# A change to a kernel

A Trainium2 kernel in raw Bass. Each change is traced through the code before it is run; then its result is given, and at the end why.

## The inputs

From the reference program:

~~~python
kernel_name = 'mk_xattn_seq_d2_seqx_r4_72e423'
~~~

The reference program's inputs, by name, type and shape:

~~~text
x: float32 [1, 2048, 256]
ctx_1024: float32 [1, 1601, 256]
L0_xattn_in_proj_w: float32 [768, 256]
L0_xattn_in_proj_b: float32 [768]
L0_xattn_out_proj_w: float32 [256, 256]
L0_xattn_out_proj_b: float32 [256]
L0_xattn_cq_w: float32 [256, 256]
L0_xattn_cq_b: float32 [256]
L0_xattn_ck_w: float32 [256, 256]
L0_xattn_ck_b: float32 [256]
L0_xattn_cv_w: float32 [256, 256]
L0_xattn_cv_b: float32 [256]
L0_xattn_co_w: float32 [256, 256]
L0_xattn_co_b: float32 [256]
L0_xattn_ff1_w: float32 [1024, 256]
L0_xattn_ff1_b: float32 [1024]
L0_xattn_ff2_w: float32 [256, 1024]
L0_xattn_ff2_b: float32 [256]
L0_xattn_ln1_g: float32 [256]
L0_xattn_ln1_b: float32 [256]
L0_xattn_ln2_g: float32 [256]
L0_xattn_ln2_b: float32 [256]
L0_xattn_ln3_g: float32 [256]
L0_xattn_ln3_b: float32 [256]
L1_xattn_attn_qkv_w: float32 [256, 768]
L1_xattn_attn_qkv_b: float32 [768]
L1_xattn_attn_proj_w: float32 [256, 256]
L1_xattn_attn_proj_b: float32 [256]
L1_xattn_crs_qkv_w: float32 [256, 768]
L1_xattn_crs_qkv_b: float32 [768]
L1_xattn_crs_proj_w: float32 [256, 256]
L1_xattn_crs_proj_b: float32 [256]
L1_xattn_mlp_fc1_w: float32 [256, 1024]
L1_xattn_mlp_fc1_b: float32 [1024]
L1_xattn_mlp_fc2_w: float32 [1024, 256]
L1_xattn_mlp_fc2_b: float32 [256]
L1_xattn_ada_w: float32 [256, 2304]
L1_xattn_ada_b: float32 [2304]
~~~

## The kernel

This version passes the check below. Parts that the changes do not touch are left out, as marked.

~~~python
import concourse.bass as bass
from concourse import mybir
from contextlib import ExitStack
FP32 = mybir.dt.float32
BF16 = mybir.dt.bfloat16
ALU = mybir.AluOpType
ACT = mybir.ActivationFunctionType
AX = mybir.AxisListType
ds = bass.ds
P = 128
S = 2048
D = 256
KC = D // P
T = S // P
BLK = 512
NBLK = S // BLK
TB = BLK // P
SC = 1601
H = 16
DK = D // H
HG = 4
G = H // HG
GW = HG * DK
# ... lines 24 to 30 left out
class Attention:
    def __init__(self, name, stages, queries, keys):
        self.name = name
        self.J = stages
        self.NQ = queries
        self.NK = keys
        self.NB = queries // BLK
        self.U = stages * self.NB
        self.KT = (keys + P - 1) // P
        self.KW = [min(P, keys - P * k) for k in range(self.KT)]
        self.NKB = (keys + BLK - 1) // BLK
        self.KBW = [min(BLK, keys - BLK * k) for k in range(self.NKB)]
        self.NI = HG * TB
        self.NARROW = self.KBW[-1] * TB <= BLK
        self.FULL = self.NKB - self.NARROW
        self.NS = TB * self.FULL + self.NARROW
        self.NA = HG * self.NS
        self.EV = 2 * self.KT
        self.M_STEP = self.KT - 1
        self.AHEAD = 3
        self.L = self.NA * self.AHEAD // self.KT
        self.VC = 4
        self.NVC = (self.KT + self.VC - 1) // self.VC
def build(nc, x, ctxT, w, out):
    ctx = ExitStack()
    with ctx:
        def sb(name, shape, dt=FP32, stack=ctx):
            return stack.enter_context(nc.sbuf_tensor(name, shape, dt))
        def lasting_sem(name):
            return ctx.enter_context(nc.semaphore(name))
        class Stage:
            last = None
            def __init__(self):
                self.stack = ExitStack()
                self.sems = []
                self.before = Stage.last
                Stage.last = self
            def sem(self, name):
                self.sems.append(self.stack.enter_context(nc.semaphore(name)))
                return self.sems[-1]
            def clear_before(self, pool):
                for s in self.before.sems if self.before else ():
                    pool.sem_clear(s)
            def end(self):
                if self.before:
                    self.before.stack.close()
        def dram(name, shape, dt=FP32):
            return nc.dram_tensor(name, shape, dt, kind="Internal").ap()
        xs = sb("xs", [P, T, D])
        hT = sb("hT", [P, KC, S])
        cT = sb("cT", [P, KC, SC])
# ... lines 82 to 84 left out
        wq = sb("wq", [P, KC, 3 * D])
        wo = sb("wo", [P, KC, D])
        wcq = sb("wcq", [P, KC, 3 * D])
        wco = sb("wco", [P, KC, D])
        cols = sb("cols", [P, w["cols"].shape[1]])
        rows = sb("rows", [P, w["rows"].shape[0], D])
        shift = sb("shift", [P, 12, 2])
        gate = sb("gate", [P, 2, 3, D])
        gbias = sb("gbias", [P, 2, 3, D])
        eps = sb("eps", [P, 2])
        O = sb("O", [P, BLK])
        sums = sb("sums", [P, DK])
# ... lines 97 to 103 stand in the diff
        attn = [Attention("a0", G, S, S), Attention("a1", G, S, SC),
                Attention("a2", 2 * G, S // 2, S // 2), Attention("a3", 2 * G, S // 2, S // 2)]
        q_dram = [dram(f"q_parts{a.name}", [a.J, GW, 3, a.NQ], BF16) for a in attn]
        k_dram = [dram(f"k_parts{a.name}", [a.J, GW, 3, a.NK], BF16) for a in attn]
        ld = {n: lasting_sem("ld_" + n) for n in ("x0", "x1", "x2", "x3", "ctx", "cols", "rows", "wq", "wo", "wcq", "wco", "wf1", "wf2", "ada",
                                          "wq2", "wo2", "wcq2", "wco2", "wf12", "wf22")}
        s_id = lasting_sem("identities_made")
        def chunked(ap):
            return ap.rearrange("(c p) n -> p c n", p=P)
        stage = Stage()
        with nc.Block() as blk:
            @blk.sync
            def _(eng):
                eng.dma_start(cols[:, :], w["cols"]).then_inc(ld["cols"], 16)
                for b in range(NBLK):
                    eng.dma_start(xs[:, b * TB:(b + 1) * TB, :], x.rearrange("(t p) d -> p t d", p=P)[:, b * TB:(b + 1) * TB, :])\
# ... lines 120 to 126 stand in the diff
                eng.dma_start(wco[:, :, :], chunked(w["co"])).then_inc(ld["wco"], 16)
            @blk.scalar
            def _(eng):
                eng.dma_start(wq[:, :, :], chunked(w["in_proj"])).then_inc(ld["wq"], 16)
            @blk.gpsimd
            def _(eng):
                eng.memset(ident[:, :], 0.0).then_inc(s_id, 1)
                eng.memset(identb[:, :], 0.0).then_inc(s_id, 1)
                eng.memset(zero[:, :], 0.0).then_inc(s_id, 1)
                eng.memset(eps[:, 0:1], 1e-5).then_inc(s_id, 1)
                eng.memset(eps[:, 1:2], 1e-6).then_inc(s_id, 1)
                eng.wait_ge(s_id, 2)
                for m in (ident, identb):
# ... lines 140 to 207 stand in the diff
            s_stat, s_var, s_std, s_rstd = (sem(n + tag) for n in ("bn_stats_done", "variance_done", "std_done", "rstd_done"))
            s_h, s_tp, s_ev = (sem(n + tag) for n in ("normed_ready", "transposed_ready", "transposed_moved"))
            s_pj, s_pjfree = sem("projected_ready" + tag), sem("projection_bank_free" + tag)
            s_y, s_yfree, s_g, s_x, s_b = (sem(n + tag) for n in ("token_major_ready", "token_major_bank_free", "gated",
                                                                  "residual_done", "bias_added"))
            OUT = attended is not None
            with ExitStack() as tmp:
                st = sb("st" + tag, [P, T, 6], FP32, tmp)
                mv = sb("mv" + tag, [P, T, 2], FP32, tmp)
                std = sb("std" + tag, [P, T], FP32, tmp)
                rstd = sb("rstd" + tag, [P, T], FP32, tmp)
                h = sb("h" + tag, [P, T, D], FP32, tmp)
                gated_y = sb("gated_y" + tag, [P, 2, 2, D], FP32, tmp)
                src = xs
                if OUT:
                    wt, wload, bias, gk, tail = attended
                    if mid:
                        src = sb("xmid" + tag, [P, T, D], FP32, tmp)
                NPART = 8
                if projected is not None:
                    jobs_of = projected
                    jobs = [(i, job) for i in sorted(jobs_of) for job in jobs_of[i]]
                    parts = sb("parts" + tag, [P, NPART, 3, BLK], BF16, tmp)
                    rest = sb("rest" + tag, [P, NPART, BLK], FP32, tmp)
                    s_q1, s_q2, s_q3 = (sem(n + tag) for n in ("part1_done", "part2_done", "part3_done"))
                    s_stored = [sem(f"parts_stored{i}" + tag) for i in range(NPART)]
                else:
                    fcol, func, mgate, (w1, w2), (s_w1, s_w2), final = mlp
                    wf1 = sb("wf1" + tag, [P, KC, F], FP32, tmp)
                    wf2 = sb("wf2" + tag, [P, FC, D], FP32, tmp)
                    hid = sb("hid" + tag, [P, FC, BLK], FP32, tmp)
                    s_hid, s_xb, s_out = (sem(n + tag) for n in ("hidden_ready", "mlp_bias_added", "stored"))
                blk = tmp.enter_context(nc.Block())
                def here(b):
                    return 0 <= b < NBLK
                def t_event(b, kc):
# ... lines 244 to 271 left out
                def project_heads(eng, b):
                    if b == NBLK - 1:
                        tail.wait(eng)
# ... lines 275 to 280 left out
                def _(eng):
                    eng.wait_ge(s_id, 7)
                    waited = set()
                    if OUT:
                        eng.wait_ge(ld[wload], 16)
                    if mlp is not None:
                        eng.wait_ge(ld[s_w1], 16)
                        eng.wait_ge(ld[s_w2], 16)
                    n = 0
                    for i in range(0, NBLK + 3):
# ... lines 291 to 295 left out
                        if here(b):
                            eng.wait_ge(s_ev, t_event(b, KC - 1) + 1)
                        if projected is not None:
                            for job in jobs_of.get(i, ()):
                                for name, value in job[2]:
                                    if name not in waited:
                                        waited.add(name)
                                        eng.wait_ge(ld[name], value)
# ... lines 304 to 323 left out
                def move_transposed(eng, b):
                    half = b // (NBLK // 2)
                    for kc in range(KC):
                        n = t_event(b, kc)
                        eng.wait_ge(s_tp, n + 1)
                        eng.activation(hT[:, kc, b * BLK:(b + 1) * BLK], ps[:, n % 3, :], ACT.Identity,
                                       bias=shift_at(kc, half), scale=scale_at(kc, half)).then_inc(s_ev, 1)
                @blk.scalar
                def _(eng):
                    eng.wait_ge(ld["cols"], 16)
                    eng.wait_ge(s_id, 7)
                    n = 0
                    for i in range(0, NBLK + 3):
                        if here(i - 1):
                            a, z = (i - 1) * TB, i * TB
                            eng.wait_ge(s_var, z)
                            eng.activation(std[:, a:z], mv[:, a:z, 1], ACT.Sqrt, bias=eps[:, e:e + 1]).then_inc(s_std, 1)
                        if here(i - 2):
                            move_transposed(eng, i - 2)
                        if projected is not None:
                            for job in jobs_of.get(i, ()):
                                _, _, _, col, _, _, nt = job
                                buf = n % NPART
                                if n >= NPART:
                                    eng.wait_ge(s_stored[buf], 16 * (n // NPART))
                                eng.wait_ge(s_pj, n + 1)
                                eng.activation(parts[:, buf, 0, 0:nt], ps[:, bank(n), 0:nt], ACT.Identity,
                                               bias=cols[:, col:col + 1]).then_inc(s_q1, 1)
                                n += 1
                        elif here(i - 3):
                            b = i - 3
                            for f in range(FC):
                                if f == 0 and b >= 1:
                                    eng.wait_ge(s_y, y_event(b - 1, True, 1) + 1)
                                eng.wait_ge(s_pj, n + 1)
                                eng.activation(hid[:, f, :], ps[:, bank(n), :], func,
                                               bias=cols[:, fcol + f:fcol + f + 1]).then_inc(s_hid, 1)
                                n += 1
                def add_product(eng, b, j, n, into, g):
# ... lines 363 to 366 left out
                    if g is None:
                        eng.tensor_tensor(v, p, v, ALU.add).then_inc(s_yfree, 1)
                    else:
                        if n >= 2:
                            eng.wait_ge(s_x, n - 1)
                        eng.tensor_tensor(gated_y[:, n % 2, :, :], p, g.to_broadcast([P, 2, D]), ALU.mult).then_inc(s_yfree, 1)
                        eng.wait_ge(s_yfree, n + 1)
                        eng.tensor_tensor(v, v, gated_y[:, n % 2, :, :], ALU.add).then_inc(s_x, 1)
                @blk.vector
                def _(eng):
                    eng.wait_ge(ld["cols"], 16)
                    n = 0
                    for i in range(0, NBLK + 3):
                        b = i - 1
                        if here(b):
                            eng.wait_ge(ld[f"x{b}"], 16)
# ... lines 383 to 398 left out
                            for t in range(b * TB, (b + 1) * TB):
                                eng.tensor_scalar(h[:, t, :], src[:, t, :], mv[:, t, 0:1], rstd[:, t:t + 1],
                                                  ALU.subtract, ALU.mult).then_inc(s_h, 1)
                        if projected is not None:
                            for job in jobs_of.get(i, ()):
                                _, _, _, col, _, _, nt = job
# ... lines 405 to 408 left out
                                eng.scalar_tensor_tensor(out=rest[:, buf, 0:nt], in0=ps[:, bank(n), 0:nt],
                                                         scalar=cols[:, col:col + 1], in1=parts[:, buf, 0, 0:nt],
                                                         op0=ALU.add, op1=ALU.subtract).then_inc(s_pjfree, 1)
# ... lines 412 to 420 left out
                def _(eng):
                    if not OUT:
                        stage.clear_before(eng)
                    if OUT:
                        eng.wait_ge(ld["rows"], 16)
                        for b in range(NBLK):
                            eng.wait_ge(ld[f"x{b}"], 16)
                            t0, t1 = b * TB, (b + 1) * TB
                            eng.tensor_tensor(src[:, t0:t1, :], xs[:, t0:t1, :], bias(b // 2).to_broadcast([P, TB, D]),
                                              ALU.add).then_inc(s_b, 1)
                        eng.wait_ge(s_b, NBLK)
                        tail.divide(eng)
                        tail.wait(eng)
                    if projected is not None:
                        for i, job in enumerate(job for _, job in jobs):
                            nt, buf = job[6], i % NPART
                            eng.wait_ge(s_q2, i + 1)
                            if i >= NPART:
                                eng.wait_ge(s_stored[buf], 16 * (i // NPART))
                            eng.tensor_tensor(parts[:, buf, 2, 0:nt], rest[:, buf, 0:nt], parts[:, buf, 1, 0:nt],
                                              ALU.subtract).then_inc(s_q3, 1)
                    else:
                        for b in range(NBLK):
                            t0, t1 = b * TB, (b + 1) * TB
                            r = gbias[:, b // 2, 2:3, :] if mgate else rows[:, ROW["ff2_b"]:ROW["ff2_b"] + 1, :]
                            eng.wait_ge(s_h, t1)
                            eng.tensor_tensor(xs[:, t0:t1, :], xs[:, t0:t1, :], r.to_broadcast([P, TB, D]),
                                              ALU.add).then_inc(s_xb, 1)
                    if OUT:
                        stage.clear_before(eng)
                @blk.sync
                def _(eng):
                    if projected is None:
                        eng.dma_start(wf1[:, :, :], chunked(w1)).then_inc(ld[s_w1], 16)
                        eng.dma_start(wf2[:, :, :], chunked(w2)).then_inc(ld[s_w2], 16)
                    if OUT:
                        tail.pack(eng)
                    if projected is not None:
                        stored = [0] * NPART
                        for i, job in enumerate(job for _, job in jobs):
                            _, _, _, _, dst, (_, t0), nt = job
                            buf = i % NPART
                            eng.wait_ge(s_q3, i + 1)
                            eng.dma_start(dst[:, :, t0:t0 + nt], parts[:, buf, :, 0:nt]).then_inc(s_stored[buf], 16)
                            stored[buf] += 16
                        for buf in range(NPART):
                            eng.wait_ge(s_stored[buf], stored[buf])
                    elif final:
                        for n in range(2 * NBLK):
                            eng.wait_ge(s_x, y_event(n // 2, True, n % 2) + 1)
                            eng.dma_start(out.rearrange("(t p) d -> p t d", p=P)[:, 2 * n:2 * n + 2, :],
                                          xs[:, 2 * n:2 * n + 2, :]).then_inc(s_out, 16)
                        eng.wait_ge(s_out, 16 * 2 * NBLK)
            stage.end()
# ... lines 475 to 481 stand in the diff
            s_qk, s_v, s_ones = sem("qk_loaded" + tag), sem("values_ready" + tag), sem("ones_ready" + tag)
            s_a, s_max, s_nm, s_m = (sem(n + tag) for n in ("search_done", "search_bank_free", "maxima_done", "max_parts"))
            s_flip, s_rows, s_laid = sem("maxima_flipped" + tag), sem("max_rows_moved" + tag), sem("max_rows_laid" + tag)
            s_sc, s_ex, s_pv = sem("scores_ready" + tag), sem("exp_done" + tag), sem("pv_done" + tag)
            s_warm = sem("table_loaded" + tag)
            s_vp, s_vb = sem("values_projected" + tag), sem("values_biased" + tag)
            v_src, v_w, v_bias, v_swap = valued
            v_tiles = a.KT * (2 if a.J > G else 1)
            s_bounce, s_spread = sem("inverses_in_dram" + tag), sem("inverses_spread" + tag)
            s_acc, s_pack, s_inv, s_att = (sem(n + tag) for n in ("accumulator_moved", "heads_packed", "sums_inverted", "heads_divided"))
            PV0 = 2
            MC = 5
            with ExitStack() as tmp:
                Q = sb("Q" + tag, [P, 2, HG, a.NQ], BF16, tmp)
                K = sb("K" + tag, [P, 2, HG, a.NK], BF16, tmp)
                V = sb("V" + tag, [P, a.KT, HG // 2, 4 * DK], FP32, tmp)
                NE = 2 + a.KT % 2
                E = sb("E" + tag, [P, NE, HG, BLK], FP32, tmp)
                mx = sb("mx" + tag, [P, a.NI, a.NKB], FP32, tmp)
                nm = sb("nm" + tag, [P, a.NI], FP32, tmp)
                nr = sb("nr" + tag, [P, 2, a.NI], FP32, tmp)
                mp = sb("mp" + tag, [P, KM, a.NI], BF16, tmp)
                mrow = sb("mrow" + tag, [KM * HG, BLK], BF16, tmp)
                PAIR = [(slice(DK, 3 * DK), 0), (slice(5 * DK, 7 * DK), 2 * DK)]
                SUMS = [(slice(0, 1), 0), (slice(4 * DK - 1, 4 * DK + 1), P // HG), (slice(P - 1, P), 3 * P // HG)]
                PACK = 16 * (len(PAIR) + len(SUMS))
                inv_dram = dram("inverses" + tag, [HG, BLK])
                def heads_at(i, par, b):
# ... lines 510 to 515 stand in the diff
                searches = a.KT - a.AHEAD
                FLIP = a.L // 3
                INVERT = a.L + (a.NA - a.L) * 4 // searches
                PART_AT = (0, 0, 1, 1, 2)
                def later(v, n):
# ... lines 521 to 532 left out
                def find_max(eng, v, k):
# ... lines 534 to 537 left out
                    for i, qt in enumerate(range(TB) if narrow else (n // a.FULL,)):
                        last = eng.matmul(ps[:, bank(place(v, k)), i * a.KBW[kb]:(i + 1) * a.KBW[kb]],
# ... lines 540 to 543 left out
                def pack(eng, u, i, par, b):
# ... lines 545 to 549 left out
                    for rows_, to in PAIR:
                        eng.dma_start(hT[p0 + to:p0 + to + 2 * DK, ds(c, 1), ds(t0, BLK)].rearrange("p a t -> p (a t)"),
# ... lines 552 to 562 left out
                def divide(eng, w, i, par, b, laid=None):
                    p0, c, t0 = heads_at(i, par, b)
                    at = hT[p0:p0 + GW, ds(c, 1), ds(t0, BLK)].rearrange("p a t -> p (a t)")
                    eng.wait_ge(s_spread, 16 * (w + 1))
                    if laid is not None:
                        eng.wait_ge(s_v, a.NVC * laid)
                    if later(w, 1):
                        eng.wait_ge(s_att, w)
                    eng.tensor_tensor(at, at, inverse[p0:p0 + GW, :], ALU.mult).then_inc(s_att, 1)
                @blk.sync
                def _(eng):
                    def load(j, par):
                        for r in range(len(Q_PARTS)):
                            for buf, src, part in ((Q, qd, Q_PARTS[r]), (K, kd, K_PARTS[r])):
                                eng.dma_start(buf[DK * r:DK * (r + 1), par, :, :].rearrange("p a h t -> p (a h) t"),
                                              src[j, :, part, :].rearrange("a (h f) t -> f (a h) t", f=DK)).then_inc(s_qk, 16)
                    def loaded(j):
                        return 16 * 2 * len(Q_PARTS) * (j + 1)
                    def stage_pair(i, last=False):
                        for par in range(2):
                            for b in range(a.NB):
                                j = 2 * i + par
                                if b == a.NB - 1 and not last:
                                    eng.wait_ge(s_sc, (j + 1) * a.NB * a.EV)
                                    eng.wait_ge(s_qk, loaded(j + 1))
                                    load(ds(j + 2, 1), ds(par, 1))
# ... lines 589 to 594 stand in the diff
                    for dst, src, s in loads:
                        eng.dma_start(dst[:, :, :], chunked(src)).then_inc(ld[s], 16)
                    eng.wait_ge(s_vb, v_tiles)
                    stage_pair(0)
                    if a.J > G:
                        with eng.Fori(1, a.J // 2 - 1) as i:
                            stage_pair(i)
                    stage_pair(a.J // 2 - 1, last=True)
                @blk.gpsimd
                def _(eng):
                    stage.clear_before(eng)
                    eng.memset(V[:, :, :, :], 1.0).then_inc(s_ones, 1)
                    eng.wait_ge(s_ones, 1)
                    eng.memset(K[KQ:KQ + KM, :, :, :], 1.0).then_inc(s_ones, 1)
                    eng.wait_ge(s_ones, 2)
                    def values(c, base):
                        k0, k1 = c * a.VC, min((c + 1) * a.VC, a.KT)
                        full = [k for k in range(k0, k1) if a.KW[k] == P]
                        for lo, n, wd in ((k0, len(full), P), (k0 + len(full), k1 - k0 - len(full), a.KW[-1])):
                            if n:
                                last = eng.tensor_copy(V[0:wd, lo:lo + n, :, DK:3 * DK],
                                                       v_all[0:wd, ds(base + lo, n), :].rearrange("p k (h f) -> p k h f", h=2))
                        last.then_inc(s_v, 1)
# ... lines 618 to 623 stand in the diff
                            for b in range(a.NB):
                                u = j * a.NB + b
                                ahead = b == a.NB - 1 and not (last and par == 1)
                                if ahead:
                                    if later(u, 1):
                                        eng.wait_ge(s_att, u)
                                    for c in range(a.NVC):
                                        eng.wait_ge(s_pv, PV0 + u * a.KT + min((c + 1) * a.VC, a.KT))
                                        values(c, (j + 1) * a.KT)
                                if not (last and par == 1 and b == a.NB - 1):
                                    divide(eng, u, i, par, b, j + 1 + ahead)
                    with eng.Fori(0, a.J // 2 - 1) as i:
                        stage_pair(i)
                    stage_pair(a.J // 2 - 1, last=True)
                def v_width(tt):
                    return a.KW[tt % a.KT]
                @blk.tensor
                def _(eng):
                    def project_values():
                        for tt in range(v_tiles):
                            nt = v_width(tt)
                            if tt >= 4:
                                eng.wait_ge(s_vb, tt - 3)
                            for kc in range(KC):
                                last = eng.matmul(ps[0:nt, tt % 4, 0:D], v_src[:, kc, tt * P:tt * P + nt],
                                                  v_w[:, kc, 2 * D:3 * D], start=(kc == 0), stop=(kc == KC - 1))
# ... lines 650 to 680 left out
                    def weigh(u, s, event, first):
# ... lines 682 to 684 left out
                        if s % a.VC == 0:
                            eng.wait_ge(s_v, (u // a.NB) * a.NVC + s // a.VC + 1)
                        for h in range(HG):
                            last = eng.matmul(ps[32 * h:32 * h + 32, 4, :], V[0:a.KW[s], s, h // 2, h % 2 * 32:h % 2 * 32 + 32], E[0:a.KW[s], ebuf(s), h, :],
# ... lines 689 to 717 left out
                            before = n
                            n += 2
                    LOADED = 16 * 2 * len(Q_PARTS)
                    eng.sem_inc(s_pv, PV0)
# ... lines 722 to 732 stand in the diff
                        unit(2 * i)
                        unit(2 * i + 1)
                    unit(a.U - 2, left=1)
                    unit(a.U - 1, left=0)
                    weigh(a.U - 1, a.KT - 1, a.U * a.EV - 2, False)
                @blk.scalar
                def _(eng):
                    def expose(u, s, event):
                        for p in range(2):
# ... lines 742 to 744 left out
                            eng.activation(E[0:a.KW[s], ebuf(s), 2 * p:2 * p + 2, :], ps[0:a.KW[s], 2 * p:2 * p + 2, :],
                                           ACT.Exp, scale=SCALE).then_inc(s_ex, 1)
                    def take_rows(u, last=False):
# ... lines 748 to 750 left out
                        eng.activation(mrow[:, :], ps[0:KM * HG, bank(0 if last else FLIP), :], ACT.Copy).then_inc(s_rows, 1)
# ... lines 752 to 756 left out
                    def move_out(u):
# ... lines 758 to 760 left out
                        eng.activation(O[:, :], ps[:, 4, :], ACT.Copy).then_inc(s_acc, 1)
                    def unit(u, left=2):
                        n = u * a.EV
                        for s in range(a.KT):
                            if s == a.M_STEP and left >= 1:
                                lay_rows(u + 1)
                            expose(u, s, n)
                            n += 2
                            if s == 0 and later(u, 1):
# ... lines 770 to 775 stand in the diff
                    unit(0)
                    unit(1)
                    with eng.Fori(1, a.U // 2 - 1) as i:
                        unit(2 * i)
# ... lines 780 to 783 left out
                @blk.vector
                def _(eng):
                    def reduce(v, k):
# ... lines 787 to 789 left out
                        if n >= TB * a.FULL:
                            i, kb = h * TB, a.FULL
                            of, to = ps[:, bank(r), 0:TB * a.KBW[kb]].rearrange("p (t k) -> p t k", t=TB), mx[:, i:i + TB, kb]
                        else:
                            i, kb = h * TB + n // a.FULL, n % a.FULL
                            of, to = ps[:, bank(r), 0:a.KBW[kb]], mx[:, i, kb:kb + 1]
# ... lines 796 to 820 left out
                    for tt in range(v_tiles):
                        nt = v_width(tt)
                        eng.wait_ge(s_vp, tt + 1)
                        eng.tensor_tensor(v_place(a, tt, nt, v_swap), ps[0:nt, tt % 4, 0:D].rearrange("p (g f) -> p g f", g=G),
                                          rows[0:nt, v_bias, :].rearrange("p (g f) -> p g f", g=G), ALU.add).then_inc(s_vb, 1)
# ... lines 826 to 845 left out
        def part_rows(dst, a, c, t0):
            half = t0 // a.NQ if a.J > G else 0
            j = half * G + c * (P // GW)
            return dst[j:j + P // GW].rearrange("j f r t -> (j f) r t"), t0 - half * (S // 2 if a.J > G else 0)
        def projections(n, wt, wload, qcol, swap=0):
            a = attn[n]
            jobs = {}
            for b in range(NBLK):
                jobs[b + 3] = []
                for which, dst in ((0, q_dram[n]), (1, k_dram[n])):
                    for c in range(KC):
                        rows_, t0 = part_rows(dst, a, c, b * BLK)
                        if which and swap:
                            rows_, _ = part_rows(dst, a, c, (b * BLK + S // 2) % S)
                        jobs[b + 3].append((hT, (lambda kc, o=which * D + c * P: wt[:, kc, o:o + P]), ((wload, 16),),
                                            qcol + which * KC + c, rows_, (b * BLK, t0), BLK))
            return jobs
        def cross_projections():
            a = attn[1]
            jobs = {i: [] for i in range(NBLK + 3)}
            wload = (("wcq", 48), ("ctx", 16))
            for b in range((SC + BLK - 1) // BLK):
                nt = min(BLK, SC - b * BLK)
                for c in range(KC):
                    rows_, _ = part_rows(k_dram[1], a, c, 0)
                    jobs[min(b, 2)].append((cT, (lambda kc, o=D + c * P: wcq[:, kc, o:o + P]), wload, COL["ck_b"] + c, rows_,
                                            (b * BLK, b * BLK), nt))
            for b in range(NBLK):
                for c in range(KC):
                    rows_, _ = part_rows(q_dram[1], a, c, 0)
                    jobs[b + 3].append((hT, (lambda kc, o=c * P: wcq[:, kc, o:o + P]), wload, COL["cq_b"] + c, rows_,
                                        (b * BLK, b * BLK), BLK))
            return jobs
        def col(name):
            return lambda kc, half: cols[:, COL[name] + kc:COL[name] + kc + 1]
        def modulation(k):
            return (lambda kc, half: shift[:, 2 * (2 * k + 1) + kc, half:half + 1],
                    lambda kc, half: shift[:, 2 * (2 * k) + kc, half:half + 1])
        def row(name):
            return lambda half: rows[:, ROW[name]:ROW[name] + 1, :]
        def gated_row(k):
# ... lines 887 to 895 stand in the diff
        dense_stage("d2", 0, col("ln3_g"), col("ln3_b"), attended=(wco, "wco", row("co_b"), None, tail),
                    mlp=(COL["ff1_b"], ACT.Gelu, False, (w["ff1"], w["ff2"]), ("wf1", "wf2"), False))
        dense_stage("d3", 1, *modulation(0), projections(2, wq, "wq2", COL["qkv2_b"]))
        tail = attention_stage(attn[2], q_dram[2], k_dram[2], (hT, wq, ROW["v2_b"], 0), ((wco, w["cproj2"], "wco2"),))
        dense_stage("d4", 1, *modulation(1), projections(3, wcq, "wcq2", COL["cqkv2_b"], 1),
                    attended=(wo, "wo2", gated_row(0), 0, tail), mid=True)
        tail = attention_stage(attn[3], q_dram[3], k_dram[3], (hT, wcq, ROW["cv2_b"], 1))
        dense_stage("d5", 1, *modulation(2), attended=(wco, "wco2", gated_row(1), 1, tail),
                    mlp=(COL["fc1_b"], ACT.Gelu_apprx_tanh, True, (w["fc12"], w["fc22"]), ("wf12", "wf22"), True))
def kernel(**inputs):
# ... lines 906 to 912 left out
    col_at, cols = {}, []
    for name, v in (("ln1_g", a[L0 + "ln1_g"]), ("ln1_b", a[L0 + "ln1_b"]), ("ln2_g", a[L0 + "ln2_g"]),
# ... lines 915 to 917 left out
                    ("fc1_b", a[L1 + "mlp_fc1_b"]), ("ada_b", a[L1 + "ada_b"])):
        col_at[name] = len(cols)
        cols += list(v.reshape(-1, 128))
    row_at, rows = {}, []
    for name, vs in (("v_b", [a[L0 + "in_proj_b"][512:]]), ("out_b", [a[L0 + "out_proj_b"]]), ("cv_b", [a[L0 + "cv_b"]]),
                     ("co_b", [a[L0 + "co_b"]]), ("ff2_b", [a[L0 + "ff2_b"]]), ("v2_b", [a[L1 + "attn_qkv_b"][512:]]),
                     ("cv2_b", [a[L1 + "crs_qkv_b"][512:]]),
                     ("gate", [a[L1 + "ada_b"][k * 256:(k + 1) * 256] for k in (2, 5, 8)]),
                     ("out2", [a[L1 + "attn_proj_b"], a[L1 + "crs_proj_b"], a[L1 + "mlp_fc2_b"]])):
        row_at[name] = len(rows)
        rows += vs
# ... lines 929 to 946 left out
~~~

## The check

Each version is built for the chip and then run in the instruction-level simulator with its race detector on. The run must end, and the outputs must be finite and agree with the reference within bounds. A version can fail by a data race, a semaphore race, a deadlock, NaN or inf, wrong values, a read of memory that it has not written, or a refusal by the build. The simulator fills memory that was never written with NaN and refuses most reads of bytes that still belong to an earlier tile. The race detector takes semaphore waits and drains, with what follows from them, as order. Queue order serves between TensorE's matmuls and transposes, except in the row-tile case below; on another engine it does not order a compute instruction's write after an earlier compute instruction's read, whatever the distance. It also counts as data races, when nothing orders them, two engines on one PSUM bank and 32-partition quadrant, reads included; two matmuls from different row tiles of one tiling mode into one bank and quadrant; and two Pool instructions in which different Q7 cores both read or both write the same 16 partitions, the cores being counted from each operand's start partition. A wait on an engine's compute instruction covers its earlier compute instructions. Most reads of SBUF or PSUM bytes last written under another tensor's name are refused, padding included.

## Change 1, to the kernel above

~~~diff
--- before.py
+++ after.py
@@ -97,7 +97,6 @@
         inverse = sb("inverse", [P, BLK])
         ps = ctx.enter_context(nc.psum_tensor("ps", [P, 8, BLK], FP32))
         until_modulation = ExitStack()
-        ada = sb("ada", [P, KC, 9 * D], FP32, until_modulation)
         zero = sb("zero", [P, P], FP32, until_modulation)
         COL = w["col_at"]
         ROW = w["row_at"]
@@ -120,7 +119,6 @@
                         .then_inc(ld[f"x{b}"], 16)
                 eng.dma_start(rows[:, :, :], w["rows"].partition_broadcast(P)).then_inc(ld["rows"], 16)
                 eng.dma_start(cT[:, :, :], chunked(ctxT)).then_inc(ld["ctx"], 16)
-                eng.dma_start(ada[:, :, :], chunked(w["ada"])).then_inc(ld["ada"], 16)
                 eng.dma_start(wo[:, :, :], chunked(w["out_proj"])).then_inc(ld["wo"], 16)
                 for i, n in enumerate(("cq", "ck", "cv")):
                     eng.dma_start(wcq[:, :, i * D:(i + 1) * D], chunked(w[n])).then_inc(ld["wcq"], 16)
@@ -140,68 +138,70 @@
                     eng.affine_select(out=m[:, :], in_=m[:, :], compare_op=ALU.not_equal, fill=1.0,
                                       base=0, pattern=[[-1, P]], channel_multiplier=1).then_inc(s_id, 1)
         stage.end()
-        def modulation_stage():
-            stage = Stage()
-            s_silu, s_modp, s_mod, s_gatep, s_gate = (stage.sem(n) for n in ("silu_done", "mod_ready", "mod_done", "gate_ready", "gate_done"))
+        class Modulation:
             VECS = (0, 1, 3, 4, 6, 7)
             GATES = (2, 5, 8)
-            with ExitStack() as tmp:
-                sil = sb("sil", [P, KC, 2], FP32, tmp)
-                silr = sb("silr", [P, KC, 2, P], FP32, tmp)
-                blk = tmp.enter_context(nc.Block())
-                @blk.gpsimd
-                def _(eng):
-                    stage.clear_before(eng)
-                @blk.scalar
-                def _(eng):
-                    eng.wait_ge(ld["ctx"], 16)
-                    eng.activation(sil[:, :, :], cT[:, :, 0:2], ACT.Silu).then_inc(s_silu, 1)
-                    eng.wait_ge(s_silu, 1)
-                    eng.wait_ge(s_id, 3)
-                    for kc in range(KC):
-                        for half in range(2):
-                            eng.activation(silr[:, kc, half, :], zero[:, :], ACT.Identity,
-                                           bias=sil[:, kc, half:half + 1]).then_inc(s_silu, 1)
-                @blk.tensor
-                def _(eng):
-                    eng.wait_ge(ld["ada"], 16)
-                    eng.wait_ge(s_silu, 1)
-                    for i, v in enumerate(VECS):
-                        for c in range(KC):
-                            for kc in range(KC):
-                                last = eng.matmul(ps[:, 0, 4 * i + 2 * c:4 * i + 2 * c + 2],
-                                                  ada[:, kc, v * D + c * P:v * D + (c + 1) * P], sil[:, kc, :],
-                                                  start=(kc == 0), stop=(kc == KC - 1))
-                    last.then_inc(s_modp, 1)
-                    eng.wait_ge(s_silu, 1 + 2 * KC)
+            NV = len(VECS) * KC
+            N = NV + 2 * len(GATES)
+            def __init__(self, sem, sb, spare):
+                nv = KC * len(self.VECS) * D
+                spare = spare[:, :, :, :].rearrange("p e h n -> p (e h n)")
+                self.vec_w = spare[:, 0:nv].rearrange("p (c n) -> p c n", c=KC)
+                self.silr = spare[:, nv:nv + KC * 2 * P].rearrange("p (c h n) -> p c h n", c=KC, h=2)
+                self.gate_w = sb("gate_weights", [P, KC, len(self.GATES), D])
+                self.sil = sb("silu_c", [P, KC, 2])
+                self.s_silu, self.s_products, self.s_moved, self.s_done = (
+                    sem(n) for n in ("silu_done", "modulation_products", "modulation_moved", "modulation_done"))
+            def load(self, eng):
+                ada = chunked(w["ada"])
+                for k, v in enumerate(self.GATES):
+                    eng.dma_start(self.vec_w[:, :, 2 * k * D:2 * (k + 1) * D], ada[:, :, (v - 2) * D:v * D]).then_inc(ld["ada"], 16)
+                    eng.dma_start(self.gate_w[:, :, k, :], ada[:, :, v * D:(v + 1) * D]).then_inc(ld["ada"], 16)
+            def silu(self, eng):
+                eng.wait_ge(ld["ctx"], 16)
+                eng.activation(self.sil[:, :, :], cT[:, :, 0:2], ACT.Silu).then_inc(self.s_silu, 1)
+                eng.wait_ge(self.s_silu, 1)
+                eng.wait_ge(s_id, 3)
+                for kc in range(KC):
                     for half in range(2):
-                        for k, v in enumerate(GATES):
-                            for kc in range(KC):
-                                last = eng.matmul(ps[:, 1 + half * 3 + k, 0:D], silr[:, kc, half, :],
-                                                  ada[:, kc, v * D:(v + 1) * D], start=(kc == 0), stop=(kc == KC - 1))
-                    last.then_inc(s_gatep, 1)
-                @blk.vector
-                def _(eng):
-                    eng.wait_ge(ld["cols"], 16)
-                    eng.wait_ge(ld["rows"], 16)
-                    eng.wait_ge(s_modp, 1)
-                    for i, v in enumerate(VECS):
-                        for c in range(KC):
-                            n = 2 * i + c
-                            b = COL["ada_b"] + 2 * v + c
-                            eng.tensor_scalar(shift[:, n, :], ps[:, 0, 2 * n:2 * n + 2], cols[:, b:b + 1], float(i % 2),
-                                              ALU.add, ALU.add).then_inc(s_mod, 1)
-                    eng.wait_ge(s_gatep, 1)
-                    for half in range(2):
-                        for k in range(3):
-                            eng.tensor_tensor(gate[:, half, k, :], ps[:, 1 + half * 3 + k, 0:D],
-                                              rows[:, ROW["gate"] + k, :], ALU.add).then_inc(s_gate, 1)
-                    eng.wait_ge(s_gate, 6)
-                    for half in range(2):
-                        for k in range(3):
-                            eng.tensor_tensor(gbias[:, half, k, :], gate[:, half, k, :],
-                                              rows[:, ROW["out2"] + k, :], ALU.mult).then_inc(s_gate, 1)
-            stage.end()
+                        eng.activation(self.silr[:, kc, half, :], zero[:, :], ACT.Identity,
+                                       bias=self.sil[:, kc, half:half + 1]).then_inc(self.s_silu, 1)
+            def product(self, eng, n):
+                if n == 0:
+                    eng.wait_ge(ld["ada"], 16 * 2 * len(self.GATES))
+                    eng.wait_ge(self.s_silu, 1 + 2 * KC)
+                for kc in range(KC):
+                    if n < self.NV:
+                        out_, lhsT, rhs = ps[:, 0, 2 * n:2 * n + 2], self.vec_w[:, kc, n * P:(n + 1) * P], self.sil[:, kc, :]
+                    else:
+                        half, k = (n - self.NV) // 3, (n - self.NV) % 3
+                        out_, lhsT, rhs = ps[:, 1 + k, half * D:(half + 1) * D], self.silr[:, kc, half, :], self.gate_w[:, kc, k, :]
+                    last = eng.matmul(out_, lhsT, rhs, start=(kc == 0), stop=(kc == KC - 1))
+                last.then_inc(self.s_products, 1)
+            def move(self, eng):
+                eng.wait_ge(ld["cols"], 16)
+                for n in range(self.NV):
+                    b = COL["ada_b"] + 2 * self.VECS[n // KC] + n % KC
+                    eng.wait_ge(self.s_products, n + 1)
+                    eng.activation(shift[:, n, :], ps[:, 0, 2 * n:2 * n + 2], ACT.Identity,
+                                   bias=cols[:, b:b + 1]).then_inc(self.s_moved, 1)
+                for n in range(self.NV, self.N):
+                    half, k = (n - self.NV) // 3, (n - self.NV) % 3
+                    eng.wait_ge(self.s_products, n + 1)
+                    eng.activation(gate[:, half, k, :], ps[:, 1 + k, half * D:(half + 1) * D], ACT.Copy).then_inc(self.s_moved, 1)
+            def finish(self, eng):
+                eng.wait_ge(ld["rows"], 16)
+                eng.wait_ge(self.s_moved, self.N)
+                scales = shift[:, :, :].rearrange("p (i v c) h -> p i v (c h)", v=2, c=KC)[:, :, 1, :]
+                eng.tensor_scalar(scales, scales, 1.0, None, ALU.add).then_inc(self.s_done, 1)
+                eng.wait_ge(self.s_done, 1)
+                for half in range(2):
+                    eng.tensor_tensor(gate[:, half, :, :], gate[:, half, :, :], rows[:, ROW["gate"]:ROW["gate"] + 3, :],
+                                      ALU.add).then_inc(self.s_done, 1)
+                    eng.wait_ge(self.s_done, 2 + 2 * half)
+                    eng.tensor_tensor(gbias[:, half, :, :], gate[:, half, :, :], rows[:, ROW["out2"]:ROW["out2"] + 3, :],
+                                      ALU.mult).then_inc(self.s_done, 1)
+                    eng.wait_ge(self.s_done, 3 + 2 * half)
         def dense_stage(tag, e, scale_at, shift_at, projected=None, mlp=None, attended=None, mid=False):
             stage = Stage()
             sem = stage.sem
@@ -475,7 +475,7 @@
         def v_place(a, tt, nt, swap):
             half = tt // a.KT ^ swap
             return v_all[0:nt, half * G * a.KT:(half + 1) * G * a.KT, :].rearrange("p (g k) f -> p g k f", g=G)[:, :, tt % a.KT, :]
-        def attention_stage(a, qd, kd, valued, loads=()):
+        def attention_stage(a, qd, kd, valued, loads=(), modulated=False):
             stage = Stage()
             sem = stage.sem
             tag = a.name
@@ -510,6 +510,7 @@
                     c, half = (i, 0) if a.J == G else (i % (G // 2), i // (G // 2))
                     return par * GW, c, half * a.NQ + b * BLK
                 warm = sb("warm" + tag, [P, 1], FP32, tmp)
+                modulation = Modulation(sem, lambda name, shape: sb(name, shape, FP32, tmp), E) if modulated else None
                 blk = tmp.enter_context(nc.Block())
                 def ebuf(s):
                     return 2 if s == a.KT - 1 and a.KT % 2 else s % 2
@@ -589,6 +590,8 @@
                                 if not (last and par == 1 and b == a.NB - 1):
                                     pack(eng, j * a.NB + b, i, par, b)
                     load(ds(0, 1), ds(0, 1))
+                    if modulation:
+                        modulation.load(eng)
                     eng.wait_ge(s_qk, loaded(0))
                     load(ds(1, 1), ds(1, 1))
                     eng.wait_ge(s_vp, v_tiles)
@@ -618,6 +621,9 @@
                     eng.wait_ge(s_vb, v_tiles)
                     for c in range(a.NVC):
                         values(c, 0)
+                    if modulation:
+                        eng.wait_ge(s_v, a.NVC)
+                        modulation.finish(eng)
                     def stage_pair(i, last=False):
                         for par in range(2):
                             j = 2 * i + par
@@ -722,11 +728,17 @@
                     project_values()
                     eng.wait_ge(s_ones, 2)
                     eng.wait_ge(s_qk, LOADED)
+                    if modulation:
+                        eng.wait_ge(s_vb, v_tiles)
                     for k in range(a.NA):
                         search(0, k)
+                        if modulation and k % 2 and 0 <= k // 2 - 8 < modulation.N:
+                            modulation.product(eng, k // 2 - 8)
                     for k in range(a.L):
                         search(1, k)
                     eng.wait_ge(s_vb, v_tiles)
+                    if modulation:
+                        eng.wait_ge(modulation.s_moved, modulation.N)
                     unit(0, first=True)
                     unit(1)
                     with eng.Fori(1, a.U // 2 - 1) as i:
@@ -770,6 +782,9 @@
                                 move_out(u - 1)
                             if s == searches + 1 and left >= 1:
                                 take_rows(u + 1, last=left == 1)
+                    if modulation:
+                        modulation.silu(eng)
+                        modulation.move(eng)
                     eng.activation(warm[:, :], eps[:, 0:1], ACT.Exp).then_inc(s_warm, 1)
                     take_rows(0)
                     lay_rows(0)
@@ -887,9 +902,8 @@
             return lambda half: gbias[:, half, k:k + 1, :]
         dense_stage("d0", 0, col("ln1_g"), col("ln1_b"),
                     projections(0, wq, "wq", COL["in_b"]))
-        modulation_stage()
+        tail = attention_stage(attn[0], q_dram[0], k_dram[0], (hT, wq, ROW["v_b"], 0), modulated=True)
         until_modulation.close()
-        tail = attention_stage(attn[0], q_dram[0], k_dram[0], (hT, wq, ROW["v_b"], 0))
         dense_stage("d1", 0, col("ln2_g"), col("ln2_b"), cross_projections(), attended=(wo, "wo", row("out_b"), None, tail))
         tail = attention_stage(attn[1], q_dram[1], k_dram[1], (cT, wcq, ROW["cv_b"], 0),
                         ((wq, w["qkv2"], "wq2"), (wo, w["proj2"], "wo2"), (wcq, w["cqkv2"], "wcq2")))
~~~

### Trace

1. Hunks, in diff order.
 - `ada` (SBUF, 2*2304 fp32 = 18432 bytes) goes. `zero` stays in `until_modulation`.
 - The first block's DMA into `ada` goes.
 - `modulation_stage` becomes class `Modulation`: weights and `silr` are views of `E`; new `gate_w` and `sil`; semaphores `s_silu`, `s_products`, `s_moved`, `s_done`; PSUM banks 0 to 3.
 - `attention_stage` gains `modulated`; a `Modulation` is built after `warm`.
 - Sync: `modulation.load` between the first two Q/K loads.
 - Pool: `finish` after the first `values`.
 - TensorE: `product` among the searches of unit 0; waits on `s_vb` and `s_moved`.
 - ScalarE: `silu` and `move` before the warm-up Exp.
 - Call site: the a0 attention runs `modulated=True`; `until_modulation.close()` follows it.

2. Space. a0 has KT = 16, so NE = 2, and `E` holds 2*4*512 = 4096 fp32 per partition. `vec_w` takes 2*6*256 = 3072 and `silr` 2*2*128 = 512, in all 3584, which fits.
 SBUF in bytes, for a0. Lasting: xs 16384, hT 16384, cT 12808, wq/wo/wcq/wco 16384, rows 13*1024 = 13312, gate and gbias 12288, O and inverse 4096, sums, shift and eps 168, cols roughly 320: 92144. `v_all` and the identities are declared in left-out lines; from their uses they are about 16384 and 768, giving 109296. Add zero 512. Stage: Q and K 65536, V 8192, E 16384, mrow 1024, small tensors about 550, gate_w 6144, sil 16. The sum is about 207650. The Trainium skill's SBUF page gives about 208 KiB usable, 212992 bytes. It fits by about 5 KiB, subject to the two estimated shapes and padding.

3. Weight loads. For `GATES` 2, 5, 8 the vector columns copied are 0:512, 768:1280 and 1536:2048, which are vectors (0,1), (3,4), (6,7). They land at 0, 512 and 1024 of `vec_w`. So `n*P` with n = 2i+c selects vector i, chunk c: n = 0 gives vector 0 chunk 0, n = 5 gives vector 3 chunk 1, n = 11 gives vector 7 chunk 1. Six DMAs add 96, and `product(0)` waits for `16 * 2 * 3` = 96, the full count. No earlier waiter on `ld["ada"]` remains.

4. `silu`. `cT` is covered by `ld["ctx"]`, and `zero` by `s_id >= 3`. `sil` is written with `s_silu` 1 and waited for. Four `silr` writes bring it to 5; TensorE waits for `1 + 2 * KC` = 5. Does anything else write those parts of `E` meanwhile? `expose` writes `E` on ScalarE, but only after scores of unit 0, which TensorE issues after `s_moved >= 18`. ScalarE itself has also waited for product 18. Reuse of `E` is closed by those two waits.

5. Placement of products. a0 has NKB = 4, KBW 512, NARROW false, FULL = 4, NS = 16, NA = 64. `k % 2 and 0 <= k // 2 - 8 < 18` first holds at k = 17 (n = 0), at k = 35 gives n = 9, and at k = 51 gives n = 17. All 18 are issued before k = 63. ScalarE needs nothing beyond them before its own `take_rows(0)`, so `s_moved` reaches 18 and no cycle of waits shows in the printed lines.

6. Banks 0 to 3 against the value projection. `project_values` writes `ps[0:nt, tt % 4, 0:D]` and VectorE reads it with `.then_inc(s_vb, 1)`. The new `eng.wait_ge(s_vb, v_tiles)` stands before the searches, so every VectorE read of banks 0 to 3 precedes product 0. The search bank function is left out; scores use 0 to 3 and the accumulator bank 4. Reuse of 0 to 3 by `unit(0)` is held by `s_moved >= 18`.

7. Products against moves inside one bank. Writer: `ps[:, 0, 2 * n:2 * n + 2]` on TensorE for n = 0 to 11, then `last.then_inc(self.s_products, 1)`. Reader: `eng.wait_ge(self.s_products, n + 1)` on ScalarE, then the activation reading `ps[:, 0, 2 * n:2 * n + 2]`.
 Trip n = 0: at k = 17 TensorE writes bank 0 columns 0:2, `s_products` becomes 1, and ScalarE may read bank 0, all four quadrants. Trip n = 1: at k = 19 TensorE writes bank 0 columns 2:4. Does anything make that write wait for the move of n = 0?

8. The waits in `product` are only under `if n == 0`: `ld["ada"]` and `s_silu`, neither of which covers a move. The move signals `s_moved`, and the only TensorE wait on it is `eng.wait_ge(modulation.s_moved, modulation.N)`, after all searches of unit 0. Between k = 17 and k = 19 stand searches 18 and 19; their waits are left out, but the semaphore they would use, `s_max` ("search_bank_free"), is by name the release of a search bank, consumed by VectorE's `reduce`. Could a search in unit 0 wait indirectly on a move? ScalarE's remaining signals (`s_warm`, `s_rows`, `s_laid`, `s_ex`, `s_acc`) come after all 18 moves, so a wait on one would stop the products that the moves need. Pool's `finish` likewise waits for all 18. Only `s_moved` carries a partial move, and it is declared in the new class, so the unchanged search cannot name it. The suspicion stays open to the end: TensorE's write for n = 1 and ScalarE's read for n = 0 are unordered, on bank 0 and all quadrants.

9. The distinct columns do not help. The Trainium skill's PSUM page says a TensorE write and a ScalarE access to one bank and quadrant collide even at disjoint columns, and asks for guarding by bank and quadrant. Two searches between products only make an actual overlap unlikely; they are not a wait, and the check counts waits as order. The same holds at n = 1 to 11, and again for gates: n = 12 writes bank 1 columns 0:256, n = 15 writes bank 1 columns 256:512, while the move of n = 12 is not waited for.

10. Accumulation bits. A later product's `start` clears the bits of bank 0, but product n is already complete by then and its data stays, so values of earlier columns are kept. Banks 1 to 3 behave alike.

11. `finish`. Moves give shift plus bias; `scales` picks odd vectors, n = 2,3, 6,7, 10,11, and adds 1.0, matching the removed `float(i % 2)`. `s_done` goes 1, then 2 and 3, then 4 and 5, each waited for exactly. All operands are SBUF, legal for Pool. `gbias` is `gate * out2`, as before. `s_v >= 4` is met by the four calls of `values(c, 0)`.

12. Stage clearing. `stage.clear_before` in a0 now clears d0's semaphores, since `modulation_stage` no longer stands between. The new semaphores belong to a0 and are cleared by the next stage. Nothing opens here.

13. Weighing. Addresses, counts, space and values close. The bank sharing of step 8 does not: from n = 1 on, each vector product writes bank 0 with no order against ScalarE's preceding read. It is present on every schedule as a missing order, so the expected first failure is a data race reported as a PSUM bank conflict between product 1 and move 0. The remaining doubt is whether the detector judges these two by order or by overlap in time.

Verdict before the run: it fails with a data race (chance of passing: 12 in 100).

### Result

The version failed with a data race.

~~~text
PsumBankConflict: PSUM bank conflict (core 0): Activation READ(ps) and the earlier PE WRITE(ps) both use PSUM bank 0, partitions 0-31, and nothing orders them: the earlier instruction is PE instruction #120 and engine Activation is only synchronized with PE instructions through #116.
Prior Instruction I-987 :  PE Matmult out=[dt.float32@ps_set+2:[[4096, 128], [1, 2]]] in=[dt.float32@silu_c_set+2:[[4, 128], [1, 2]], dt.float32@Ea0_set+1664:[[4096, 128], [1, 128]]] start_tensor_calc=False stop_tensor_calc=True tile_size=(128, 128) tile_position=(0, 0)  update:S[modulation_products]++1
Current Instruction I-4532 : ACT Activation wait:S[modulation_products]>=1 out=[dt.float32@shift_set:[[24, 128], [1, 2]]] in=[dt.float32@ps_set:[[4096, 128], [1, 2]], dt.float32@cols_set+50:[[68, 128], [1, 1]], 1, 0] func=ActivationFunctionType.Identity  update:S[modulation_moved]++1
~~~

## Trying a fix

Steps 7 to 9 found it: PE #120 is the closing matmul of product 1 (`ps`+2, `Ea0`+1664 = 1536 + 128), while move 0's `modulation_products>=1` reaches only #116. Each product after the first must wait for the preceding moves, which also orders the gate banks.

~~~diff
--- before.py
+++ after.py
@@ -171,4 +171,6 @@
                     eng.wait_ge(ld["ada"], 16 * 2 * len(self.GATES))
                     eng.wait_ge(self.s_silu, 1 + 2 * KC)
+                else:
+                    eng.wait_ge(self.s_moved, n)
                 for kc in range(KC):
                     if n < self.NV:
~~~

Product n now starts after moves 0 to n-1, and move n still waits for product n, so banks 0 to 3 have alternating ownership. Move n-1 needs only products already issued, so no waiting cycle forms. The patch takes no space and adds no semaphore. What remains is a fault hidden by the first, perhaps in the left-out search banks or waits; the old place of the `s_vb` wait makes a search in banks 0 to 3 unlikely. Chance of passing: 88 in 100.

The patched version passed the check.

The run confirms that `eng.wait_ge(self.s_moved, n)` cures the fault and that no left-out search line, guessed at in the forecast, brings another; it was not run on a chip. "must wait for the preceding moves" is too strong: `move` could instead wait for all of a bank's products. The patch gives up overlap between banks: product 12 opens bank 1, yet waits for move 11 in bank 0. The gate waits were not tested alone.

## Why change 1 failed

The rule comes from the check's text: two engines on one PSUM bank and quadrant need an order, whatever the columns. Before the change one `s_modp` increment followed all vector products and one `s_gatep` increment followed all gate products, so VectorE read a bank only when its products were complete.

A run on a chip can go wrong when the two overlap: the Trainium skill's PSUM page reports an error and wrong read data. Such an overlap here was not run on a chip.

The trace in hindsight. Steps 7 and 8 decided it: `product` waits only at n == 0, which leaves the next product free of the preceding move.

Step 2 rested on estimates for left-out buffers and for `cols`; the message prints a row of 68 values, 272 bytes, and the build's success settles the space doubt. Steps 6 and 8 rested on left-out search lines for bank choice and waits; the failing run confirms that no search orders this pair.

Step 9's gate hazard, products 12 and 15 in bank 1, is the same slip at another place and was not reported by name. The patched version closes it too, since product 15 waits for 15 moves, the move of product 12 among them. Step 13's doubt about the detector is settled: it reported the pair for want of order.

To carry over. When several matmul groups share a PSUM bank and quadrant and another engine drains them one by one, check that each drain waits for the last group written there, or that the next group waits for the drain; disjoint columns do not separate them.
